# A change to a kernel

A Trainium2 kernel in raw Bass. Each change is traced through the code before it is run; then its result is given, and at the end why.

## The inputs

From the reference program:

~~~python
kernel_name = 'mk_sandwich_d1_jaxref_r4_669de5'
~~~

The reference program's inputs, by name, type and shape:

~~~text
L0_attn_x: float32 [1, 4096, 256]
L0_attn_w_qkv: float32 [256, 768]
L0_attn_b_qkv: float32 [768]
L0_attn_w_proj: float32 [256, 256]
L0_attn_b_proj: float32 [256]
L0_ffn_q_proj_w: float32 [128, 256]
L0_ffn_router_w: float32 [48, 128]
L0_ffn_aux_keys: float32 [1024, 128]
L0_ffn_aux_values: float32 [1024, 256]
L0_ffn_reliability_mask: float32 [1024]
L0_ffn_unc_w1: float32 [64, 256]
L0_ffn_unc_b1: float32 [64]
L0_ffn_unc_w2: float32 [1, 64]
L0_ffn_unc_b2: float32 [1]
L0_ffn_gate_w1: float32 []
L0_ffn_gate_bias: float32 []
~~~

## The kernel

This version passes the check below. Parts that the changes do not touch are left out, as marked.

~~~python
from contextlib import ExitStack
import concourse.bass as bass
from concourse import mybir
F32 = mybir.dt.float32
BF16 = mybir.dt.bfloat16
ALU = mybir.AluOpType
ACT = mybir.ActivationFunctionType
AX = mybir.AxisListType
P = 128
CH = 512
EPS = 1e-5
NB = 3
SLOT_Q = [0, 0, 1, 0, 1, 2]
SLOT_K = [0, 1, 0, 2, 1, 0]
TAKEN = -3.0e38
def sandwich_kernel(nc, x, w_qkv, b_qkv, w_proj, b_proj, q_proj_w, router_w, aux_keys, aux_values,
                    reliability_mask, unc_w1, unc_b1, unc_w2, unc_b2, gate_w1, gate_bias, out):
    _, T, C = x.shape
    H = 16
    D = C // H
    NT = T // P
    NC = T // CH
    TPC = CH // P
    CC = C // P
    BOT = q_proj_w.shape[0]
    RD = router_w.shape[0]
    N = aux_keys.shape[0]
    NV = N // P
    F1 = unc_w1.shape[0]
    SCALE = float(D) ** -0.5
    RSQ = float(RD) ** -0.5
    ROWS = 6 * D
    MROWS = 3
    KG = NT // 2
    AHEAD = 2
    PAIRS = NC // 2
    ITS = H * PAIRS
    LEAD = 6
    W3_LOADS = 14
    MASKROW = 64
    assert ROWS == 96 and C == 256 and T == 4096 and BOT == P and RD <= MASKROW and N == 1024
    x_t = x[0].rearrange("(t p) c -> p t c", p=P)
    out_t = out[0].rearrange("(t p) c -> p t c", p=P)
    parts_dram = nc.dram_tensor("qk_parts", (2, 3, C, T), BF16, kind="Internal").ap()
    with ExitStack() as ctx:
        def sb(name, shape, dt=F32):
            return ctx.enter_context(nc.sbuf_tensor(name, shape, dt))
        def sem(name):
            return ctx.enter_context(nc.semaphore(name))
        ps = ctx.enter_context(nc.psum_tensor("ps", [P, 8, CH], F32))
        x_sb = sb("x_sb", [P, NT, C])
        v_all = sb("v_all", [P, NT * C])
        attn = sb("attn", [P, NC * TPC * C + 8 * D])
        work = sb("work", [P, 8192])
        q_raw = sb("q_raw", [P, NB * T // 2])
        k_raw = sb("k_raw", [P, NB * T // 2])
        v_head = sb("v_head", [P, NB, NT, 32])
        o_sb = sb("o_sb", [P, CH])
        ident = sb("ident", [P, P])
        ident_bf = sb("ident_bf", [P, P], BF16)
        sel = sb("sel", [P, 2 * (D + 1)])
# ... lines 62 to 70 left out
        nm_parts = sb("nm_parts", [P, TPC, MROWS], BF16)
        rinv = sb("rinv", [P, TPC, 2])
        lead = sb("lead", [P, 1])
        q_stack = q_raw[:, :].bitcast(BF16).rearrange("p (b t) -> p b t", b=NB)
        k_stack = k_raw[:, :].bitcast(BF16).rearrange("p (b t) -> p b t", b=NB)
        v_rows = v_all[:, :].rearrange("p (t c) -> p t c", c=C)
        xn = work[:, 0:1024].rearrange("p (t c) -> p t c", t=TPC)
        wqkv = work[:, 2048:3584].rearrange("p (k n) -> p k n", k=CC)
        qk_f32 = k_raw[:, 0:4 * CH].rearrange("p (g t) -> p g t", g=4)
        qk_rest = k_raw[:, 4 * CH:8 * CH].rearrange("p (g t) -> p g t", g=4)
        qk_part = q_raw[:, 0:6 * CH].bitcast(BF16).rearrange("p (g r t) -> p g r t", g=4, r=3)
        bv = work[:, 3584:4096].rearrange("p (a c) -> p a c", a=2)
        bqk = work[:, 4096:4100]
        xnT = attn[:, 0:NC * CC * CH].rearrange("p (c k t) -> p c k t", c=NC, k=CC)
        v_src = [work[:, 1024 * b:1024 * (b + 1)].rearrange("p (k t) -> p k t", k=CC) for b in range(2)]
        probs = work[:, :].rearrange("p (r j t) -> p r j t", r=4, j=4)
        v_head_flat = v_head[:, :, :, :].rearrange("p b t d -> p (b t d)")
        stage_a = v_head_flat[:, 1024:2048].rearrange("p (t c) -> p t c", t=TPC)
        aT = v_head_flat[:, 2048:3072].rearrange("p (k t) -> p k t", k=CC)
        stage_h = work[:, 3072:4096].rearrange("p (t c) -> p t c", t=TPC)
        hT = work[:, 4096:5120].rearrange("p (k t) -> p k t", k=CC)
        queryT = work[:, 5120:5632]
# ... lines 93 to 98 left out
        picked = [v.rearrange("p (a n) -> p a n", a=2) for v in picked_flat]
        wts = [v.rearrange("p (a n) -> p a n", a=2) for v in wts_flat]
        sc_bank = [4, 6]
        values = k_raw[:, 2048:4096].rearrange("p (v c) -> p v c", v=NV)
        rkT = k_raw[:, 4096:5120]
        wproj = k_raw[:, 5120:5632].rearrange("p (k n) -> p k n", k=CC)
        bproj = k_raw[:, 5632:6144].rearrange("p (a c) -> p a c", a=2)
        keys = q_raw[:, 2048:3072].rearrange("p (v c) -> p v c", v=NV)
        keysT = q_raw[:, 3072:4096]
        qpw = q_raw[:, 4096:4352]
        qpT = q_raw[:, 4352:4608].rearrange("p (k n) -> p k n", k=CC)
        routw = q_raw[:, 4608:4736]
        routT = q_raw[:, 4736:4736 + RD]
        u1w = q_raw[:, 4800:5056]
        u1T = q_raw[:, 5056:5184].rearrange("p (k n) -> p k n", k=CC)
        ones = q_raw[:, 5184:5312]
        small = q_raw[:, 5312:5376]
        u1b, u2w, u2b, gw, gb = (small[:, i:i + 1] for i in range(5))
        lvs, lvm, lvr = (small[:, i:i + 1] for i in range(5, 8))
        nbias, wsum, wrec = (small[:, i:i + TPC] for i in range(8, 8 + 3 * TPC, TPC))
        lv, learned, gate, gtmp = (q_raw[:, i:i + NT] for i in range(5376, 5376 + 4 * NT, NT))
        top8 = q_raw[:, 5504:5536].rearrange("p (i e) -> p i e", i=TPC)
        o_mv = q_raw[:, 5536:5568].rearrange("p (b t s) -> p b t s", b=4, s=2)
        o_rstd, o_nmean, o_shift = (q_raw[:, i:i + 16].rearrange("p (b t) -> p b t", b=4) for i in range(5568, 5616, 16))
        wT = q_raw[:, 0:1024].rearrange("p (v t) -> p v t", v=NV)
        wT2 = q_raw[:, 0:1024].rearrange("p (a n) -> p a n", a=2)
        attn_h = attn[:, 8 * D:].rearrange("p (h t d) -> p h t d", h=H, t=NT)
        def agg_tile(n):
            return attn_h[:, :, bass.ds(n, 1), :].rearrange("p h a d -> p (h a) d")
# ... lines 128 to 131 left out
        consts = sem("consts")
# ... lines 133 to 139 left out
        xnT_ready = sem("xnT_ready")
        qk_ready = sem("qk_ready")
        f_ready = sem("f_ready")
        split_own = sem("split_own")
        two_parts = sem("two_parts")
        split_done = sem("split_done")
        parts_out = [sem(f"parts_out{g}") for g in range(4)]
        vsrc_ready = sem("vsrc_ready")
# ... lines 148 to 150 left out
        stack_in = [sem(f"stack_in{b}") for b in range(NB)]
        s_ready = sem("s_ready")
        exp_done = sem("exp_done")
# ... lines 154 to 157 left out
        vhead_ready = sem("vhead_ready")
        pv_done = sem("pv_done")
# ... lines 160 to 166 left out
        pool_passed = sem("pool_passed")
        pe_passed = sem("pe_passed")
# ... lines 169 to 176 left out
        aT_ready = sem("aT_ready")
# ... lines 178 to 216 left out
        CREDIT = {exp_done: 2, max_used: 2, pv_done: 4, o_evac: 1, comb_used: 1, nmparts_ready: 1, negmax_ready: 1,
# ... lines 218 to 223 left out
        def _(sp):
            for c in range(NC):
                sp.dma_start(x_sb[:, TPC * c:TPC * (c + 1), :], x_t[:, TPC * c:TPC * (c + 1), :]).then_inc(x_in[min(c, 2)], 16)
            with sp.Fori(0, NC) as c:
                for g in range(4):
                    sp.wait_ge(split_done, c * 4 + (g + 1 + CREDIT[split_done]))
                    dst = parts_dram[g // 2, :, (g % 2) * P:(g % 2 + 1) * P, bass.ds(c * CH, CH)]
                    sp.dma_start(dst.rearrange("r f t -> f r t"), qk_part[:, g, :, :]).then_inc(parts_out[g], 16)
            for g in range(4):
                sp.wait_ge(parts_out[g], 16 * (NC + 1))
            def load_stack(h, b):
                for s in range(6):
                    for stack, qk, part in ((k_stack, 1, SLOT_K[s]), (q_stack, 0, SLOT_Q[s])):
                        sp.dma_start(stack[D * s:D * (s + 1), b, 0:T], parts_dram[qk, part, bass.ds(h * D, D), :]
                                     ).then_inc(stack_in[b], 16)
            for b in range(NB):
                load_stack(b, b)
            with sp.Fori(1, H // NB) as r:
                for b in range(NB):
                    sp.wait_ge(pv_done, r * (NB * PAIRS * KG) + ((b - 2) * PAIRS * KG + CREDIT[pv_done]))
                    load_stack(r * NB + b, b)
            sp.wait_ge(pv_done, (H - 3) * PAIRS * KG + CREDIT[pv_done])
            load_stack(H - 1, (H - 1) % NB)
            sp.wait_ge(pv_done, (ITS - PAIRS) * KG + CREDIT[pv_done])
            sp.wait_ge(w3_init, 2)
            for dst, src in (
                (wproj, w_proj.rearrange("(k p) n -> p k n", p=P)),
# ... lines 251 to 272 left out
        def _(pool):
# ... lines 274 to 291 left out
            def powers(n, own, rs):
                pool.sem_inc(pool_passed, 1)
                pool.tensor_scalar(veps[:, 0:TPC], mv[:, 0:TPC, 1], EPS, None, ALU.add).then_inc(own, 1)
                pool.wait_ge(own, n)
                pool.tensor_tensor(rstd[:, 0:TPC], veps[:, 0:TPC], minus_half[:, 0:TPC], ALU.pow).then_inc(rs, 1)
            def x_powers(c):
                pool.wait_ge(st_done, c + 1)
                powers(c + 1, rstd_own, rstd_done)
            def third_part(c, g):
                pool.wait_ge(two_parts, c * 4 + (g + 1))
                pool.tensor_tensor(qk_part[:, g, 2, :], qk_rest[:, g, :], qk_part[:, g, 1, :],
                                   ALU.subtract).then_inc(split_done, 1)
            x_powers(0)
            x_powers(1)
            with pool.Fori(0, NC - 2) as c:
                third_part(c, 0)
                third_part(c, 1)
                x_powers(c + 2)
                third_part(c, 2)
                third_part(c, 3)
            with pool.Fori(NC - 2, NC) as c:
                for g in range(4):
                    third_part(c, g)
            pool.memset(sel[:], 0.0).then_inc(consts, 1)
            pool.memset(o_sb[:], 1.0).then_inc(consts, 1)
            pool.memset(v_head[:], 0.0).then_inc(consts, 1)
            pool.wait_ge(consts, 7)
            pool.memset(k_stack[ROWS:ROWS + MROWS, :, :], 1.0).then_inc(consts, 1)
            pool.wait_ge(consts, 8)
            pool.memset(v_head[:, :, :, D], 1.0).then_inc(consts, 1)
            pool.wait_ge(consts, 9)
            for j in range(4):
                half = sel[:, (j // 2) * (D + 1):(j // 2 + 1) * (D + 1)]
                pool.affine_select(out=half, in_=half, compare_op=ALU.not_equal, fill=1.0, base=-32 * j,
                                   pattern=[[-1, D + 1]], channel_multiplier=1).then_inc(consts, 1)
                pool.wait_ge(consts, 10 + j)
            def copy_v(h, b):
                pool.tensor_copy(v_head[:, b, :, 0:D], v_rows[:, :, bass.ds(h * D, D)]).then_inc(vhead_ready, 1)
            with pool.Fori(0, NC) as c:
                for j in range(2):
                    pool.wait_ge(v_evac, c * 2 + (j + 1 + CREDIT[v_evac]))
                    pair = v_rows[:, bass.ds(c * TPC + 2 * j, 2), :]
                    pool.tensor_tensor(pair, pair, bv, ALU.add).then_inc(v_biased, 1)
            pool.wait_ge(v_biased, 2 * NC)
            copy_v(0, 0)
            def split_max(mi):
                pool.wait_ge(negmax_ready, mi + 1 + CREDIT[negmax_ready])
                pool.wait_ge(mrow_ready, mi + CREDIT[mrow_ready])
                pool.sem_inc(pool_passed, 1)
                pool.tensor_copy(nm_parts[:, :, 0], negmax[:, :]).then_inc(pool_own, 1)
                pool.wait_ge(pool_own, mi * 4 + 1)
                pool.tensor_tensor(nm_rest[:, 0, :], negmax[:, :], nm_parts[:, :, 0], ALU.subtract).then_inc(pool_own, 1)
                pool.wait_ge(pool_own, mi * 4 + 2)
                pool.sem_inc(pool_passed, 1)
                pool.tensor_copy(nm_parts[:, :, 1], nm_rest[:, 0, :]).then_inc(pool_own, 1)
                pool.wait_ge(pool_own, mi * 4 + 3)
                pool.tensor_tensor(nm_rest[:, 1, :], nm_rest[:, 0, :], nm_parts[:, :, 1], ALU.subtract).then_inc(pool_own, 1)
                pool.wait_ge(pool_own, mi * 4 + 4)
                pool.sem_inc(pool_passed, 1)
                pool.tensor_copy(nm_parts[:, :, 2], nm_rest[:, 1, :]).then_inc(nmparts_ready, 1)
            with pool.Fori(0, AHEAD) as c:
                split_max(c)
            with pool.Fori(0, H // NB) as r:
                for b in range(NB):
                    pool.wait_ge(pv_done, r * (NB * PAIRS * KG) + (b * PAIRS * KG + CREDIT[pv_done]))
                    pool.sem_inc(pool_passed, 1)
                    copy_v(r * NB + (b + 1), (b + 1) % NB)
                    with pool.Fori(0, NC) as c:
                        split_max(r * (NB * NC) + c + (b * NC + AHEAD))
            pool.wait_ge(pv_done, (ITS - PAIRS) * KG + CREDIT[pv_done])
            pool.memset(rkT, 0.0).then_inc(w3_init, 1)
            pool.memset(ones, 1.0).then_inc(w3_init, 1)
            with pool.Fori(H * NC - NC + AHEAD, H * NC) as c:
                split_max(c)
# ... lines 366 to 372 left out
            def block_powers(c):
                for k in range(2):
                    pool.wait_ge(var_ready, c * 2 + (k + 1))
                    powers(c * 2 + (k + 1), pow_own, rs_ready)
# ... lines 377 to 415 left out
        def _(act):
            act.wait_ge(primed, 1)
            act.activation(lead[:, :], ident[:, 0:1], ACT.Copy)
            def move_xnT(c):
                act.wait_ge(t_ready, c + 1)
                act.activation(xnT[:, bass.ds(c, 1), :, :].rearrange("p a k t -> p (a k) t"), ps[:, 0:2, :],
                               ACT.Copy).then_inc(xnT_ready, 1)
            def evacuate_qk(c, g):
                act.wait_ge(qk_ready, c * 4 + (g + 1))
                act.wait_ge(split_done, c * 4 + (g + 1))
                act.wait_ge(parts_out[g], c * 16 + 16)
                act.activation(qk_f32[:, g, :], ps[:, 2 + g, :], ACT.Identity,
                               bias=bqk[:, g:g + 1]).then_inc(f_ready, 1)
                act.activation(qk_part[:, g, 0, :], ps[:, 2 + g, :], ACT.Identity,
                               bias=bqk[:, g:g + 1]).then_inc(f_ready, 1)
            move_xnT(0)
            act.wait_ge(w_in, 48)
# ... lines 433 to 439 left out
            def copy_xnT(c, b):
                act.wait_ge(v_ready, c * 2 + (CREDIT[v_ready] - 2))
                act.activation(v_src[b], xnT[:, bass.ds(c, 1), :, :].rearrange("p a k t -> p (a k) t"),
                               ACT.Copy).then_inc(vsrc_ready, 1)
            def evacuate_v(c):
                for j in range(2):
                    act.wait_ge(v_ready, c * 2 + (j + 1 + CREDIT[v_ready]))
                    act.activation(v_rows[:, bass.ds(c * TPC + 2 * j, 2), :],
                                   ps[:, 4 + j, :].rearrange("p (a c) -> p a c", a=2), ACT.Copy).then_inc(v_evac, 1)
# ... lines 449 to 455 left out
            evacuate_v(NC - 1)
            def move_max_row(b, c, n):
                act.wait_ge(mrow_ready, n + 1 + CREDIT[mrow_ready])
                act.activation(q_stack[ROWS:ROWS + MROWS, b, bass.ds(c * CH, CH)], ps[0:MROWS, 7, :],
                               ACT.Copy).then_inc(mrow_done, 1)
            def exponential(g, i, it):
                if i == 0:
                    act.wait_ge(pv_done, it * KG + (g + 1))
                act.wait_ge(s_ready, it * (4 * KG) + (4 * g + i + 1))
                act.activation(probs[:, g % 4, i, :], ps[:, 4 + i % 2, :], ACT.Exp, scale=SCALE).then_inc(exp_done, 1)
            def move_aT(c):
                act.wait_ge(aT_psum, c + 1 + CREDIT[aT_psum])
                act.wait_ge(y_psum, c * 2 + CREDIT[y_psum])
                act.activation(aT, ps[:, 0:2, :], ACT.Copy).then_inc(aT_ready, 1)
            def attend(it, next_row, move_after={}):
                for g in range(KG):
                    for i in range(4):
                        if g in (8, KG - 1) and i == 2 and next_row:
                            odd = g // (KG - 1)
                            move_max_row(next_row[0], next_row[1] + odd, it * 2 + (2 + odd))
                        if g or i >= 2:
                            exponential(g, i, it)
                    if g in move_after:
                        move_aT(move_after[g])
                if next_row:
                    exponential(0, 0, it + 1)
                    exponential(0, 1, it + 1)
                act.wait_ge(pv_done, it * KG + (KG + CREDIT[pv_done]))
                act.wait_ge(comb_ready, it + 1)
                act.activation(o_sb[:, :], ps[:, 6, :], ACT.Copy).then_inc(o_evac, 1)
            move_max_row(0, 0, 0)
            move_max_row(0, 1, 1)
            exponential(0, 0, 0)
            exponential(0, 1, 0)
            with act.Fori(0, H // NB) as r:
                for b in range(NB):
                    first = r * (NB * PAIRS) + b * PAIRS
                    with act.Fori(0, PAIRS - 1) as j:
                        attend(first + j, (b, j * 2 + 2))
                    attend(first + (PAIRS - 1), ((b + 1) % NB, 0))
            with act.Fori(0, PAIRS - 1) as j:
                attend(j + (H - 1) * PAIRS, (0, j * 2 + 2))
            attend(ITS - 1, None, {5: 0, 12: 1})
            def move_wT(c, i):
                n = c * TPC + i
                act.wait_ge(wT_psum, n + 1 + CREDIT[wT_psum])
                act.wait_ge(agg_psum, n + CREDIT[agg_psum])
                act.activation(wT2, ps[:, 0:2, :], ACT.Copy).then_inc(wT_ready, 1)
            def exponentials(c, i):
                n = c * TPC + i
# ... lines 506 to 509 left out
            def stage_block(c):
                act.wait_ge(h_ready, c + 1)
                act.wait_ge(hT_psum, c + CREDIT[hT_psum])
                act.activation(stage_h, v_rows[:, bass.ds(c * TPC, TPC), :], ACT.Copy).then_inc(stage_h_ready, 1)
# ... lines 514 to 549 left out
        def _(dve):
# ... lines 551 to 560 left out
            def x_tile(c, i):
                return x_sb[:, bass.ds(c * TPC + i, 1), :].rearrange("p a c -> p (a c)")
            def x_stats(c):
                tile_stats(lambda i: x_tile(c, i), c, st_own).then_inc(st_done, 1)
            def norm_chunk(c):
                dve.wait_ge(rstd_done, c + 1)
                for i in range(TPC):
                    dve.tensor_scalar(xn[:, i, :], x_tile(c, i), mv[:, i, 0:1], rstd[:, i:i + 1],
                                      ALU.subtract, ALU.mult).then_inc(xn_ready, 1)
            def split(c, g):
                f, rest, part = qk_f32[:, g, :], qk_rest[:, g, :], qk_part[:, g, :, :]
                dve.wait_ge(f_ready, c * 8 + (2 * (g + 1) + CREDIT[f_ready]))
                dve.tensor_tensor(rest, f, part[:, 0, :], ALU.subtract).then_inc(split_own, 1)
                dve.wait_ge(split_own, c * 4 + (g + 1))
                dve.tensor_copy(part[:, 1, :], rest).then_inc(two_parts, 1)
            dve.wait_ge(x_in[0], 16)
            x_stats(0)
            dve.wait_ge(primed, 1)
# ... lines 579 to 620 left out
            def h_tile(c, i):
                return v_rows[:, bass.ds(c * TPC + i, 1), :].rearrange("p a c -> p (a c)")
            def project_out(c):
                for j in range(2):
                    dve.wait_ge(y_psum, c * 2 + (j + 1 + CREDIT[y_psum]))
                    dve.tensor_tensor(v_rows[:, bass.ds(c * TPC + 2 * j, 2), :], ps[:, 2 + j, :].rearrange("p (a c) -> p a c", a=2),
                                      bproj, ALU.add).then_inc(y_evac, 1)
            def projected_stats(c):
                dve.wait_ge(y_evac, c * 2 + (2 + CREDIT[y_evac]))
                tile_stats(lambda i: h_tile(c, i), c * 7, y_own).then_inc(var_ready, 1)
# ... lines 631 to 639 left out
            def block_stats(c):
                dve.wait_ge(y_own, c * 7 + 3)
                tile_stats(lambda i: x_tile(c, i), c * 7 + 3, y_own).then_inc(var_ready, 1)
# ... lines 643 to 735 left out
            def step(sem_, n, ins):
                ins.then_inc(sem_, 1)
                dve.wait_ge(sem_, n)
# ... lines 739 to 779 left out
        def _(pe):
# ... lines 781 to 793 left out
            def xnT_block(c, k):
                return xnT[:, bass.ds(c, 1), k, :].rearrange("p a t -> p (a t)")
            def project_v(c, b, j):
                pe.wait_ge(vsrc_ready, c + 1)
                pe.wait_ge(v_evac, c * 2 + (j + 1))
                for a in range(2):
                    i = 2 * j + a
                    for k in range(CC):
                        last = pe.matmul(ps[:, 4 + j, C * a:C * (a + 1)], v_src[b][:, k, P * i:P * (i + 1)],
                                         wqkv[:, k, 2 * C:3 * C], start=(k == 0), stop=(k == CC - 1))
                last.then_inc(v_ready, 1)
# ... lines 805 to 821 left out
            def max_pair(k, mi, b1, c):
                pe.wait_ge(max_used, mi * 16 + (k + 1))
                for e in range(2):
                    last = pe.matmul(ps[:, 2 * (k % 2) + e, :], q_stack[0:ROWS, b1, bass.ds(c * CH + (k // 4) * P, P)],
                                     k_stack[0:ROWS, b1, CH * (2 * (k % 4) + e):CH * (2 * (k % 4) + e + 1)],
                                     start=True, stop=True)
                last.then_inc(m_ready, 1)
            def score(g, i, it, b, j):
                pe.wait_ge(exp_done, it * (4 * KG) + (4 * g + i + 1))
                tile = 2 * g + i % 2
                pe.matmul(ps[:, 4 + i % 2, :], k_stack[0:ROWS + MROWS, b, P * tile:P * (tile + 1)],
                          q_stack[0:ROWS + MROWS, b, bass.ds(j * (2 * CH) + (i // 2) * CH, CH)],
                          start=True, stop=True).then_inc(s_ready, 1)
            def weighted_values(g, it, b):
                pe.wait_ge(exp_done, it * (4 * KG) + (4 * g + 4 + CREDIT[exp_done]))
                if g == 0:
                    pe.wait_ge(o_evac, it + 1)
                for i in range(4):
                    last = pe.matmul(ps[32 * i:32 * i + 32, 6, :], v_head[:, b, 2 * g + i % 2, :], probs[:, g % 4, i, :],
                                     start=(g == 0), stop=(g == KG - 1))
                last.then_inc(pv_done, 1)
            def combine(it):
                pe.wait_ge(o_evac, it + 1)
                pe.wait_ge(comb_used, it + 1)
                for i in range(TPC):
                    last = pe.matmul(ps[:, 7, 64 * i:64 * i + 2 * (D + 1)], o_sb[:, P * i:P * (i + 1)], sel[:, :],
                                     start=True, stop=True)
                last.then_inc(comb_ready, 1)
            def max_row(n, combined):
                pe.wait_ge(nmparts_ready, n + 1 + CREDIT[nmparts_ready])
                pe.wait_ge(mrow_done, n + CREDIT[mrow_done])
                pe.wait_ge(comb_used, combined + CREDIT[comb_used])
                for i in range(TPC):
                    last = pe.matmul(ps[0:MROWS, 7, P * i:P * (i + 1)], nm_parts[:, i, :], ident_bf[:, :],
                                     start=True, stop=True)
                last.then_inc(mrow_ready, 1)
            def first_scores(it, b, j):
                pe.wait_ge(mrow_done, it * 2 + (1 + CREDIT[mrow_done]))
                score(0, 0, it, b, j)
                score(0, 1, it, b, j)
            def attend(it, b, j, ahead, following, extra={}):
                for g in range(KG):
                    if g:
                        score(g, 0, it, b, j)
                        score(g, 1, it, b, j)
                        weighted_values(g - 1, it, b)
                    else:
                        pe.wait_ge(mrow_done, it * 2 + (2 + CREDIT[mrow_done]))
                    score(g, 2, it, b, j)
                    score(g, 3, it, b, j)
                    for p in (LEAD + 2 * g, LEAD + 2 * g + 1):
                        if p // 16 < len(ahead):
                            max_pair(p % 16, it * 2 + (AHEAD + p // 16), *ahead[p // 16])
                    if g == 1:
                        combine(it)
                    if g in (7, KG - 2) and following:
                        max_row(it * 2 + (AHEAD + g // (KG - 2)), it + 1)
                    if g in extra:
                        extra[g]()
                if following:
                    first_scores(it + 1, *following)
                weighted_values(KG - 1, it, b)
            pe.wait_ge(stack_in[0], 16 * 12)
            with pe.Fori(0, AHEAD) as c:
                for k in range(16):
                    max_pair(k, c, 0, c)
                    if k % 4 == 1:
                        project_v(c * 2 + (NC // 2 + k // 8), k // 8, k // 4 % 2)
            max_row(0, 0)
            for k in range(LEAD):
                max_pair(k, AHEAD, 0, AHEAD)
            max_row(1, 0)
            pe.wait_ge(vhead_ready, 1)
            first_scores(0, 0, 0)
            with pe.Fori(0, H // NB) as r:
                for b in range(NB):
                    first = r * (NB * PAIRS) + b * PAIRS
                    b1 = (b + 1) % NB
                    pe.wait_ge(vhead_ready, r * NB + (b + 1))
                    pe.sem_inc(pe_passed, 1)
                    with pe.Fori(0, PAIRS - 2) as j:
                        attend(first + j, b, j, [(b, j * 2 + c) for c in (2, 3, 4)], (b, j + 1))
                    pe.wait_ge(stack_in[b1], (r + 1 + (b + 1) // NB) * (16 * 12))
                    attend(first + (PAIRS - 2), b, PAIRS - 2, [(b, NC - 2), (b, NC - 1), (b1, 0)], (b, PAIRS - 1))
                    attend(first + (PAIRS - 1), b, PAIRS - 1, [(b1, 0), (b1, 1), (b1, 2)], (b1, 0))
            def transpose_weights():
                pe.wait_ge(w3_in, 16 * W3_LOADS)
                pe.wait_ge(max_used, H * NC * 16 + CREDIT[max_used])
                for v in range(NV):
                    pe.transpose(ps[:, v // 4, P * (v % 4):P * (v % 4 + 1)], keys[:, v, :], ident[:, :])
                for k in range(CC):
                    pe.transpose(ps[:, 2, P * k:P * (k + 1)], qpw[:, P * k:P * (k + 1)], ident[:, :])
                    pe.transpose(ps[:, 2, 3 * P + F1 * k:3 * P + F1 * (k + 1)], u1w[0:F1, P * k:P * (k + 1)],
                                 ident[0:F1, 0:F1])
                pe.transpose(ps[:, 2, 2 * P:2 * P + RD], routw[0:RD, :], ident[0:RD, 0:RD]).then_inc(w3_t, 1)
            def route_keys():
                pe.wait_ge(w3_e, 4)
# ... lines 919 to 921 left out
            def attn_transpose(c):
                pe.wait_ge(stage_a_ready, c + 1)
                transpose_chunk(stage_a, aT_psum)
            def project_out(c, j):
                pe.wait_ge(aT_ready, c + 1)
                pe.wait_ge(y_evac, c * 2 + (j + 1))
                for a in range(2):
                    i = 2 * j + a
                    for k in range(CC):
                        last = pe.matmul(ps[:, 2 + j, C * a:C * (a + 1)], aT[:, k, P * i:P * (i + 1)], wproj[:, k, :],
                                         start=(k == 0), stop=(k == CC - 1))
                last.then_inc(y_psum, 1)
            def first_transpose():
                pe.wait_ge(w3_e, 6)
                attn_transpose(0)
            first = (H - 1) * PAIRS
            pe.wait_ge(vhead_ready, H)
            with pe.Fori(0, PAIRS - 2) as j:
                attend(j + first, 0, j, [(0, j * 2 + c) for c in (2, 3, 4)], (0, j + 1))
            attend(ITS - 2, 0, PAIRS - 2, [(0, NC - 2), (0, NC - 1)], (0, PAIRS - 1))
            attend(ITS - 1, 0, PAIRS - 1, [], None,
                   {1: transpose_weights, 3: route_keys, 5: first_transpose, 7: lambda: project_out(0, 0),
# ... lines 944 to 1011 left out
INPUTS = ["L0_attn_x", "L0_attn_w_qkv", "L0_attn_b_qkv", "L0_attn_w_proj", "L0_attn_b_proj", "L0_ffn_q_proj_w",
          "L0_ffn_router_w", "L0_ffn_aux_keys", "L0_ffn_aux_values", "L0_ffn_reliability_mask", "L0_ffn_unc_w1",
          "L0_ffn_unc_b1", "L0_ffn_unc_w2", "L0_ffn_unc_b2", "L0_ffn_gate_w1", "L0_ffn_gate_bias"]
def kernel(**inputs):
# ... lines 1016 to 1020 left out
    for name in INPUTS:
        a = np.ascontiguousarray(inputs[name])
        arrays[name] = a
        args.append(nc.dram_tensor(name, a.shape, mybir.dt.from_np(a.dtype), kind="ExternalInput").ap())
    shape = arrays["L0_attn_x"].shape
    args.append(nc.dram_tensor("out", shape, F32, kind="ExternalOutput").ap())
# ... lines 1027 to 1030 left out
~~~

## The check

Each version is built for the chip and then run in the instruction-level simulator with its race detector on. The run must end, and the outputs must be finite and agree with the reference within bounds. A version can fail by a data race, a semaphore race, a deadlock, NaN or inf, wrong values, a read of memory that it has not written, or a refusal by the build. The simulator fills memory that was never written with NaN and refuses most reads of bytes that still belong to an earlier tile. The race detector takes semaphore waits and drains, with what follows from them, as order. Queue order serves between TensorE's matmuls and transposes, except in the row-tile case below; on another engine it does not order a compute instruction's write after an earlier compute instruction's read, whatever the distance. It also counts as data races, when nothing orders them, two engines on one PSUM bank and 32-partition quadrant, reads included; two matmuls from different row tiles of one tiling mode into one bank and quadrant; and two Pool instructions in which different Q7 cores both read or both write the same 16 partitions, the cores being counted from each operand's start partition. A wait on an engine's compute instruction covers its earlier compute instructions. Most reads of SBUF or PSUM bytes last written under another tensor's name are refused, padding included.

## Change 1, to the kernel above

~~~diff
--- before.py
+++ after.py
@@ -3,15 +3,18 @@
 from concourse import mybir
 F32 = mybir.dt.float32
 BF16 = mybir.dt.bfloat16
+F32R = mybir.dt.float32r
 ALU = mybir.AluOpType
 ACT = mybir.ActivationFunctionType
 AX = mybir.AxisListType
 P = 128
 CH = 512
 EPS = 1e-5
-NB = 3
-SLOT_Q = [0, 0, 1, 0, 1, 2]
-SLOT_K = [0, 1, 0, 2, 1, 0]
+NB = 2
+HALF = 64
+SLOT_ROW = [0, 16, 48, 64, 80, 96]
+SLOT_Q = [0, 0, 1, 0, 0, 1]
+SLOT_K = [0, 1, 0, 0, 1, 0]
 TAKEN = -3.0e38
 def sandwich_kernel(nc, x, w_qkv, b_qkv, w_proj, b_proj, q_proj_w, router_w, aux_keys, aux_values,
                     reliability_mask, unc_w1, unc_b1, unc_w2, unc_b2, gate_w1, gate_bias, out):
@@ -29,8 +32,10 @@
     F1 = unc_w1.shape[0]
     SCALE = float(D) ** -0.5
     RSQ = float(RD) ** -0.5
-    ROWS = 6 * D
+    ROWS = 3 * D
+    MROW = 2 * D
     MROWS = 3
+    LOADS = 2 * len(SLOT_ROW)
     KG = NT // 2
     AHEAD = 2
     PAIRS = NC // 2
@@ -38,10 +43,10 @@
     LEAD = 6
     W3_LOADS = 14
     MASKROW = 64
-    assert ROWS == 96 and C == 256 and T == 4096 and BOT == P and RD <= MASKROW and N == 1024
+    assert D == 16 and H % NB == 0 and C == 256 and T == 4096 and BOT == P and RD <= MASKROW and N == 1024
     x_t = x[0].rearrange("(t p) c -> p t c", p=P)
     out_t = out[0].rearrange("(t p) c -> p t c", p=P)
-    parts_dram = nc.dram_tensor("qk_parts", (2, 3, C, T), BF16, kind="Internal").ap()
+    parts_dram = nc.dram_tensor("qk_parts", (2, 2, C, T), F32, kind="Internal").ap()
     with ExitStack() as ctx:
         def sb(name, shape, dt=F32):
             return ctx.enter_context(nc.sbuf_tensor(name, shape, dt))
@@ -51,10 +56,16 @@
         x_sb = sb("x_sb", [P, NT, C])
         v_all = sb("v_all", [P, NT * C])
         attn = sb("attn", [P, NC * TPC * C + 8 * D])
-        work = sb("work", [P, 8192])
-        q_raw = sb("q_raw", [P, NB * T // 2])
-        k_raw = sb("k_raw", [P, NB * T // 2])
+        work = sb("work", [P, 6656])
+        q_at = nc.sbuf_base
+        q_stack = sb("q_stack", [P, NB, T], F32R)
+        k_at = nc.sbuf_base
+        k_stack = sb("k_stack", [P, NB, T], F32R)
+        q_raw = nc.alloc_sbuf_tensor_at("q_raw", [P, NB * T], F32, offset=q_at)
+        k_raw = nc.alloc_sbuf_tensor_at("k_raw", [P, NB * T], F32, offset=k_at)
+        qk_part = nc.alloc_sbuf_tensor_at("qk_part", [P, 4, 2, CH], F32, offset=q_at)
         v_head = sb("v_head", [P, NB, NT, 32])
+        aT = sb("aT", [P, CC, CH])
         o_sb = sb("o_sb", [P, CH])
         ident = sb("ident", [P, P])
         ident_bf = sb("ident_bf", [P, P], BF16)
@@ -71,22 +82,17 @@
         nm_parts = sb("nm_parts", [P, TPC, MROWS], BF16)
         rinv = sb("rinv", [P, TPC, 2])
         lead = sb("lead", [P, 1])
-        q_stack = q_raw[:, :].bitcast(BF16).rearrange("p (b t) -> p b t", b=NB)
-        k_stack = k_raw[:, :].bitcast(BF16).rearrange("p (b t) -> p b t", b=NB)
         v_rows = v_all[:, :].rearrange("p (t c) -> p t c", c=C)
         xn = work[:, 0:1024].rearrange("p (t c) -> p t c", t=TPC)
         wqkv = work[:, 2048:3584].rearrange("p (k n) -> p k n", k=CC)
         qk_f32 = k_raw[:, 0:4 * CH].rearrange("p (g t) -> p g t", g=4)
-        qk_rest = k_raw[:, 4 * CH:8 * CH].rearrange("p (g t) -> p g t", g=4)
-        qk_part = q_raw[:, 0:6 * CH].bitcast(BF16).rearrange("p (g r t) -> p g r t", g=4, r=3)
         bv = work[:, 3584:4096].rearrange("p (a c) -> p a c", a=2)
         bqk = work[:, 4096:4100]
         xnT = attn[:, 0:NC * CC * CH].rearrange("p (c k t) -> p c k t", c=NC, k=CC)
         v_src = [work[:, 1024 * b:1024 * (b + 1)].rearrange("p (k t) -> p k t", k=CC) for b in range(2)]
-        probs = work[:, :].rearrange("p (r j t) -> p r j t", r=4, j=4)
+        probs = work[:, 0:2 * 4 * CH].rearrange("p (r j t) -> p r j t", r=2, j=4)
         v_head_flat = v_head[:, :, :, :].rearrange("p b t d -> p (b t d)")
         stage_a = v_head_flat[:, 1024:2048].rearrange("p (t c) -> p t c", t=TPC)
-        aT = v_head_flat[:, 2048:3072].rearrange("p (k t) -> p k t", k=CC)
         stage_h = work[:, 3072:4096].rearrange("p (t c) -> p t c", t=TPC)
         hT = work[:, 4096:5120].rearrange("p (k t) -> p k t", k=CC)
         queryT = work[:, 5120:5632]
@@ -99,27 +105,27 @@
         picked = [v.rearrange("p (a n) -> p a n", a=2) for v in picked_flat]
         wts = [v.rearrange("p (a n) -> p a n", a=2) for v in wts_flat]
         sc_bank = [4, 6]
-        values = k_raw[:, 2048:4096].rearrange("p (v c) -> p v c", v=NV)
-        rkT = k_raw[:, 4096:5120]
-        wproj = k_raw[:, 5120:5632].rearrange("p (k n) -> p k n", k=CC)
-        bproj = k_raw[:, 5632:6144].rearrange("p (a c) -> p a c", a=2)
-        keys = q_raw[:, 2048:3072].rearrange("p (v c) -> p v c", v=NV)
-        keysT = q_raw[:, 3072:4096]
-        qpw = q_raw[:, 4096:4352]
-        qpT = q_raw[:, 4352:4608].rearrange("p (k n) -> p k n", k=CC)
-        routw = q_raw[:, 4608:4736]
-        routT = q_raw[:, 4736:4736 + RD]
-        u1w = q_raw[:, 4800:5056]
-        u1T = q_raw[:, 5056:5184].rearrange("p (k n) -> p k n", k=CC)
-        ones = q_raw[:, 5184:5312]
-        small = q_raw[:, 5312:5376]
+        values = k_raw[:, 4096:6144].rearrange("p (v c) -> p v c", v=NV)
+        rkT = k_raw[:, 6144:7168]
+        wproj = k_raw[:, 7168:7680].rearrange("p (k n) -> p k n", k=CC)
+        bproj = k_raw[:, 7680:8192].rearrange("p (a c) -> p a c", a=2)
+        keys = q_raw[:, 4096:5120].rearrange("p (v c) -> p v c", v=NV)
+        keysT = q_raw[:, 5120:6144]
+        qpw = q_raw[:, 6144:6400]
+        qpT = q_raw[:, 6400:6656].rearrange("p (k n) -> p k n", k=CC)
+        routw = q_raw[:, 6656:6784]
+        routT = q_raw[:, 6784:6784 + RD]
+        u1w = q_raw[:, 6848:7104]
+        u1T = q_raw[:, 7104:7232].rearrange("p (k n) -> p k n", k=CC)
+        ones = q_raw[:, 7232:7360]
+        small = q_raw[:, 7360:7424]
         u1b, u2w, u2b, gw, gb = (small[:, i:i + 1] for i in range(5))
         lvs, lvm, lvr = (small[:, i:i + 1] for i in range(5, 8))
         nbias, wsum, wrec = (small[:, i:i + TPC] for i in range(8, 8 + 3 * TPC, TPC))
-        lv, learned, gate, gtmp = (q_raw[:, i:i + NT] for i in range(5376, 5376 + 4 * NT, NT))
-        top8 = q_raw[:, 5504:5536].rearrange("p (i e) -> p i e", i=TPC)
-        o_mv = q_raw[:, 5536:5568].rearrange("p (b t s) -> p b t s", b=4, s=2)
-        o_rstd, o_nmean, o_shift = (q_raw[:, i:i + 16].rearrange("p (b t) -> p b t", b=4) for i in range(5568, 5616, 16))
+        lv, learned, gate, gtmp = (q_raw[:, i:i + NT] for i in range(7424, 7424 + 4 * NT, NT))
+        top8 = q_raw[:, 7552:7584].rearrange("p (i e) -> p i e", i=TPC)
+        o_mv = q_raw[:, 7584:7616].rearrange("p (b t s) -> p b t s", b=4, s=2)
+        o_rstd, o_nmean, o_shift = (q_raw[:, i:i + 16].rearrange("p (b t) -> p b t", b=4) for i in range(7616, 7664, 16))
         wT = q_raw[:, 0:1024].rearrange("p (v t) -> p v t", v=NV)
         wT2 = q_raw[:, 0:1024].rearrange("p (a n) -> p a n", a=2)
         attn_h = attn[:, 8 * D:].rearrange("p (h t d) -> p h t d", h=H, t=NT)
@@ -140,8 +146,7 @@
         xnT_ready = sem("xnT_ready")
         qk_ready = sem("qk_ready")
         f_ready = sem("f_ready")
-        split_own = sem("split_own")
-        two_parts = sem("two_parts")
+        rows_set = sem("rows_set")
         split_done = sem("split_done")
         parts_out = [sem(f"parts_out{g}") for g in range(4)]
         vsrc_ready = sem("vsrc_ready")
@@ -232,18 +237,16 @@
             for g in range(4):
                 sp.wait_ge(parts_out[g], 16 * (NC + 1))
             def load_stack(h, b):
-                for s in range(6):
-                    for stack, qk, part in ((k_stack, 1, SLOT_K[s]), (q_stack, 0, SLOT_Q[s])):
-                        sp.dma_start(stack[D * s:D * (s + 1), b, 0:T], parts_dram[qk, part, bass.ds(h * D, D), :]
+                for row, pq, pk in zip(SLOT_ROW, SLOT_Q, SLOT_K):
+                    for stack, qk, part in ((k_stack, 1, pk), (q_stack, 0, pq)):
+                        sp.dma_start(stack[row:row + D, b, 0:T].bitcast(F32), parts_dram[qk, part, bass.ds(h * D, D), :]
                                      ).then_inc(stack_in[b], 16)
-            for b in range(NB):
-                load_stack(b, b)
+            load_stack(0, 1)
+            load_stack(1, 0)
             with sp.Fori(1, H // NB) as r:
-                for b in range(NB):
-                    sp.wait_ge(pv_done, r * (NB * PAIRS * KG) + ((b - 2) * PAIRS * KG + CREDIT[pv_done]))
-                    load_stack(r * NB + b, b)
-            sp.wait_ge(pv_done, (H - 3) * PAIRS * KG + CREDIT[pv_done])
-            load_stack(H - 1, (H - 1) % NB)
+                for u in range(NB):
+                    sp.wait_ge(pv_done, r * (NB * PAIRS * KG) + ((u - 1) * PAIRS * KG + CREDIT[pv_done]))
+                    load_stack(r * NB + u, 1 - u)
             sp.wait_ge(pv_done, (ITS - PAIRS) * KG + CREDIT[pv_done])
             sp.wait_ge(w3_init, 2)
             for dst, src in (
@@ -297,34 +300,25 @@
             def x_powers(c):
                 pool.wait_ge(st_done, c + 1)
                 powers(c + 1, rstd_own, rstd_done)
-            def third_part(c, g):
-                pool.wait_ge(two_parts, c * 4 + (g + 1))
-                pool.tensor_tensor(qk_part[:, g, 2, :], qk_rest[:, g, :], qk_part[:, g, 1, :],
-                                   ALU.subtract).then_inc(split_done, 1)
-            x_powers(0)
-            x_powers(1)
-            with pool.Fori(0, NC - 2) as c:
-                third_part(c, 0)
-                third_part(c, 1)
-                x_powers(c + 2)
-                third_part(c, 2)
-                third_part(c, 3)
-            with pool.Fori(NC - 2, NC) as c:
-                for g in range(4):
-                    third_part(c, g)
+            with pool.Fori(0, NC) as c:
+                x_powers(c)
             pool.memset(sel[:], 0.0).then_inc(consts, 1)
             pool.memset(o_sb[:], 1.0).then_inc(consts, 1)
             pool.memset(v_head[:], 0.0).then_inc(consts, 1)
             pool.wait_ge(consts, 7)
-            pool.memset(k_stack[ROWS:ROWS + MROWS, :, :], 1.0).then_inc(consts, 1)
+            pool.memset(v_head[:, :, :, D], 1.0).then_inc(consts, 1)
             pool.wait_ge(consts, 8)
-            pool.memset(v_head[:, :, :, D], 1.0).then_inc(consts, 1)
-            pool.wait_ge(consts, 9)
             for j in range(4):
                 half = sel[:, (j // 2) * (D + 1):(j // 2 + 1) * (D + 1)]
                 pool.affine_select(out=half, in_=half, compare_op=ALU.not_equal, fill=1.0, base=-32 * j,
                                    pattern=[[-1, D + 1]], channel_multiplier=1).then_inc(consts, 1)
-                pool.wait_ge(consts, 10 + j)
+                pool.wait_ge(consts, 9 + j)
+            pool.wait_ge(split_done, 4 * NC + CREDIT[split_done])
+            pool.memset(k_stack[MROW:MROW + D, :, :].bitcast(F32), 1.0).then_inc(rows_set, 1)
+            for g in range(4):
+                pool.wait_ge(parts_out[g], 16 * (NC + 1))
+            pool.memset(q_stack[MROW:MROW + D, :, :].bitcast(F32), 0.0).then_inc(rows_set, 1)
+            pool.wait_ge(rows_set, 2)
             def copy_v(h, b):
                 pool.tensor_copy(v_head[:, b, :, 0:D], v_rows[:, :, bass.ds(h * D, D)]).then_inc(vhead_ready, 1)
             with pool.Fori(0, NC) as c:
@@ -333,7 +327,7 @@
                     pair = v_rows[:, bass.ds(c * TPC + 2 * j, 2), :]
                     pool.tensor_tensor(pair, pair, bv, ALU.add).then_inc(v_biased, 1)
             pool.wait_ge(v_biased, 2 * NC)
-            copy_v(0, 0)
+            copy_v(0, 1)
             def split_max(mi):
                 pool.wait_ge(negmax_ready, mi + 1 + CREDIT[negmax_ready])
                 pool.wait_ge(mrow_ready, mi + CREDIT[mrow_ready])
@@ -351,13 +345,16 @@
                 pool.tensor_copy(nm_parts[:, :, 2], nm_rest[:, 1, :]).then_inc(nmparts_ready, 1)
             with pool.Fori(0, AHEAD) as c:
                 split_max(c)
-            with pool.Fori(0, H // NB) as r:
-                for b in range(NB):
-                    pool.wait_ge(pv_done, r * (NB * PAIRS * KG) + (b * PAIRS * KG + CREDIT[pv_done]))
-                    pool.sem_inc(pool_passed, 1)
-                    copy_v(r * NB + (b + 1), (b + 1) % NB)
-                    with pool.Fori(0, NC) as c:
-                        split_max(r * (NB * NC) + c + (b * NC + AHEAD))
+            def next_head(h, b):
+                pool.wait_ge(pv_done, h * (PAIRS * KG) + CREDIT[pv_done])
+                pool.sem_inc(pool_passed, 1)
+                copy_v(h + 1, 1 - b)
+                with pool.Fori(0, NC) as c:
+                    split_max(h * NC + c + AHEAD)
+            with pool.Fori(0, H // NB - 1) as r:
+                next_head(r * NB, 1)
+                next_head(r * NB + 1, 0)
+            next_head(H - 2, 1)
             pool.wait_ge(pv_done, (ITS - PAIRS) * KG + CREDIT[pv_done])
             pool.memset(rkT, 0.0).then_inc(w3_init, 1)
             pool.memset(ones, 1.0).then_inc(w3_init, 1)
@@ -426,7 +423,7 @@
                 act.wait_ge(parts_out[g], c * 16 + 16)
                 act.activation(qk_f32[:, g, :], ps[:, 2 + g, :], ACT.Identity,
                                bias=bqk[:, g:g + 1]).then_inc(f_ready, 1)
-                act.activation(qk_part[:, g, 0, :], ps[:, 2 + g, :], ACT.Identity,
+                act.activation(qk_part[:, g, 0, :].bitcast(F32R), ps[:, 2 + g, :], ACT.Identity,
                                bias=bqk[:, g:g + 1]).then_inc(f_ready, 1)
             move_xnT(0)
             act.wait_ge(w_in, 48)
@@ -456,17 +453,17 @@
             evacuate_v(NC - 1)
             def move_max_row(b, c, n):
                 act.wait_ge(mrow_ready, n + 1 + CREDIT[mrow_ready])
-                act.activation(q_stack[ROWS:ROWS + MROWS, b, bass.ds(c * CH, CH)], ps[0:MROWS, 7, :],
+                act.activation(q_stack[MROW:MROW + MROWS, b, bass.ds(c * CH, CH)], ps[0:MROWS, 7, :],
                                ACT.Copy).then_inc(mrow_done, 1)
             def exponential(g, i, it):
                 if i == 0:
-                    act.wait_ge(pv_done, it * KG + (g + 1))
+                    act.wait_ge(pv_done, it * KG + (g - 1 + CREDIT[pv_done]))
                 act.wait_ge(s_ready, it * (4 * KG) + (4 * g + i + 1))
-                act.activation(probs[:, g % 4, i, :], ps[:, 4 + i % 2, :], ACT.Exp, scale=SCALE).then_inc(exp_done, 1)
+                act.activation(probs[:, g % 2, i, :], ps[:, 4 + i % 2, :], ACT.Exp, scale=SCALE).then_inc(exp_done, 1)
             def move_aT(c):
                 act.wait_ge(aT_psum, c + 1 + CREDIT[aT_psum])
                 act.wait_ge(y_psum, c * 2 + CREDIT[y_psum])
-                act.activation(aT, ps[:, 0:2, :], ACT.Copy).then_inc(aT_ready, 1)
+                act.activation(aT[:, :, :], ps[:, 0:2, :], ACT.Copy).then_inc(aT_ready, 1)
             def attend(it, next_row, move_after={}):
                 for g in range(KG):
                     for i in range(4):
@@ -483,16 +480,19 @@
                 act.wait_ge(pv_done, it * KG + (KG + CREDIT[pv_done]))
                 act.wait_ge(comb_ready, it + 1)
                 act.activation(o_sb[:, :], ps[:, 6, :], ACT.Copy).then_inc(o_evac, 1)
-            move_max_row(0, 0, 0)
-            move_max_row(0, 1, 1)
+            act.wait_ge(rows_set, 2)
+            move_max_row(1, 0, 0)
+            move_max_row(1, 1, 1)
             exponential(0, 0, 0)
             exponential(0, 1, 0)
-            with act.Fori(0, H // NB) as r:
-                for b in range(NB):
-                    first = r * (NB * PAIRS) + b * PAIRS
-                    with act.Fori(0, PAIRS - 1) as j:
-                        attend(first + j, (b, j * 2 + 2))
-                    attend(first + (PAIRS - 1), ((b + 1) % NB, 0))
+            def attend_head(h, b):
+                with act.Fori(0, PAIRS - 1) as j:
+                    attend(h * PAIRS + j, (b, j * 2 + 2))
+                attend(h * PAIRS + (PAIRS - 1), (1 - b, 0))
+            with act.Fori(0, H // NB - 1) as r:
+                attend_head(r * NB, 1)
+                attend_head(r * NB + 1, 0)
+            attend_head(H - 2, 1)
             with act.Fori(0, PAIRS - 1) as j:
                 attend(j + (H - 1) * PAIRS, (0, j * 2 + 2))
             attend(ITS - 1, None, {5: 0, 12: 1})
@@ -568,11 +568,9 @@
                     dve.tensor_scalar(xn[:, i, :], x_tile(c, i), mv[:, i, 0:1], rstd[:, i:i + 1],
                                       ALU.subtract, ALU.mult).then_inc(xn_ready, 1)
             def split(c, g):
-                f, rest, part = qk_f32[:, g, :], qk_rest[:, g, :], qk_part[:, g, :, :]
                 dve.wait_ge(f_ready, c * 8 + (2 * (g + 1) + CREDIT[f_ready]))
-                dve.tensor_tensor(rest, f, part[:, 0, :], ALU.subtract).then_inc(split_own, 1)
-                dve.wait_ge(split_own, c * 4 + (g + 1))
-                dve.tensor_copy(part[:, 1, :], rest).then_inc(two_parts, 1)
+                dve.tensor_tensor(qk_part[:, g, 1, :].bitcast(F32R), qk_f32[:, g, :], qk_part[:, g, 0, :],
+                                  ALU.subtract).then_inc(split_done, 1)
             dve.wait_ge(x_in[0], 16)
             x_stats(0)
             dve.wait_ge(primed, 1)
@@ -822,22 +820,23 @@
             def max_pair(k, mi, b1, c):
                 pe.wait_ge(max_used, mi * 16 + (k + 1))
                 for e in range(2):
-                    last = pe.matmul(ps[:, 2 * (k % 2) + e, :], q_stack[0:ROWS, b1, bass.ds(c * CH + (k // 4) * P, P)],
-                                     k_stack[0:ROWS, b1, CH * (2 * (k % 4) + e):CH * (2 * (k % 4) + e + 1)],
+                    last = pe.matmul(ps[:, 2 * (k % 2) + e, :],
+                                     q_stack[HALF:HALF + ROWS, b1, c * CH + (k // 4) * P:c * CH + (k // 4 + 1) * P],
+                                     k_stack[HALF:HALF + ROWS, b1, CH * (2 * (k % 4) + e):CH * (2 * (k % 4) + e + 1)],
                                      start=True, stop=True)
                 last.then_inc(m_ready, 1)
             def score(g, i, it, b, j):
                 pe.wait_ge(exp_done, it * (4 * KG) + (4 * g + i + 1))
                 tile = 2 * g + i % 2
-                pe.matmul(ps[:, 4 + i % 2, :], k_stack[0:ROWS + MROWS, b, P * tile:P * (tile + 1)],
-                          q_stack[0:ROWS + MROWS, b, bass.ds(j * (2 * CH) + (i // 2) * CH, CH)],
-                          start=True, stop=True).then_inc(s_ready, 1)
+                at = j * (2 * CH) + (i // 2) * CH
+                pe.matmul(ps[:, 4 + i % 2, :], k_stack[0:HALF, b, P * tile:P * (tile + 1)],
+                          q_stack[0:HALF, b, at:at + CH], start=True, stop=True).then_inc(s_ready, 1)
             def weighted_values(g, it, b):
                 pe.wait_ge(exp_done, it * (4 * KG) + (4 * g + 4 + CREDIT[exp_done]))
                 if g == 0:
                     pe.wait_ge(o_evac, it + 1)
                 for i in range(4):
-                    last = pe.matmul(ps[32 * i:32 * i + 32, 6, :], v_head[:, b, 2 * g + i % 2, :], probs[:, g % 4, i, :],
+                    last = pe.matmul(ps[32 * i:32 * i + 32, 6, :], v_head[:, b, 2 * g + i % 2, :], probs[:, g % 2, i, :],
                                      start=(g == 0), stop=(g == KG - 1))
                 last.then_inc(pv_done, 1)
             def combine(it):
@@ -860,18 +859,21 @@
                 score(0, 0, it, b, j)
                 score(0, 1, it, b, j)
             def attend(it, b, j, ahead, following, extra={}):
+                def max_ahead(p):
+                    if p // 16 < len(ahead):
+                        max_pair(p % 16, it * 2 + (AHEAD + p // 16), *ahead[p // 16])
                 for g in range(KG):
                     if g:
                         score(g, 0, it, b, j)
+                        max_ahead(LEAD + 2 * g)
                         score(g, 1, it, b, j)
                         weighted_values(g - 1, it, b)
                     else:
                         pe.wait_ge(mrow_done, it * 2 + (2 + CREDIT[mrow_done]))
+                        max_ahead(LEAD + 2 * g)
                     score(g, 2, it, b, j)
+                    max_ahead(LEAD + 2 * g + 1)
                     score(g, 3, it, b, j)
-                    for p in (LEAD + 2 * g, LEAD + 2 * g + 1):
-                        if p // 16 < len(ahead):
-                            max_pair(p % 16, it * 2 + (AHEAD + p // 16), *ahead[p // 16])
                     if g == 1:
                         combine(it)
                     if g in (7, KG - 2) and following:
@@ -881,29 +883,35 @@
                 if following:
                     first_scores(it + 1, *following)
                 weighted_values(KG - 1, it, b)
-            pe.wait_ge(stack_in[0], 16 * 12)
-            with pe.Fori(0, AHEAD) as c:
+            def attend_head(h, b):
+                first = h * PAIRS
+                pe.wait_ge(vhead_ready, h + 1)
+                pe.sem_inc(pe_passed, 1)
+                for j in range(PAIRS - 2):
+                    attend(first + j, b, j, [(b, j * 2 + c) for c in (2, 3, 4)], (b, j + 1))
+                return first
+            def next_loaded(h, b, n):
+                first = attend_head(h, b)
+                pe.wait_ge(stack_in[1 - b], n * (16 * LOADS))
+                attend(first + (PAIRS - 2), b, PAIRS - 2, [(b, NC - 2), (b, NC - 1), (1 - b, 0)], (b, PAIRS - 1))
+                attend(first + (PAIRS - 1), b, PAIRS - 1, [(1 - b, 0), (1 - b, 1), (1 - b, 2)], (1 - b, 0))
+            pe.wait_ge(stack_in[1], 16 * LOADS)
+            for c in range(AHEAD):
                 for k in range(16):
-                    max_pair(k, c, 0, c)
+                    max_pair(k, c, 1, c)
                     if k % 4 == 1:
                         project_v(c * 2 + (NC // 2 + k // 8), k // 8, k // 4 % 2)
             max_row(0, 0)
             for k in range(LEAD):
-                max_pair(k, AHEAD, 0, AHEAD)
+                max_pair(k, AHEAD, 1, AHEAD)
             max_row(1, 0)
             pe.wait_ge(vhead_ready, 1)
-            first_scores(0, 0, 0)
-            with pe.Fori(0, H // NB) as r:
-                for b in range(NB):
-                    first = r * (NB * PAIRS) + b * PAIRS
-                    b1 = (b + 1) % NB
-                    pe.wait_ge(vhead_ready, r * NB + (b + 1))
-                    pe.sem_inc(pe_passed, 1)
-                    with pe.Fori(0, PAIRS - 2) as j:
-                        attend(first + j, b, j, [(b, j * 2 + c) for c in (2, 3, 4)], (b, j + 1))
-                    pe.wait_ge(stack_in[b1], (r + 1 + (b + 1) // NB) * (16 * 12))
-                    attend(first + (PAIRS - 2), b, PAIRS - 2, [(b, NC - 2), (b, NC - 1), (b1, 0)], (b, PAIRS - 1))
-                    attend(first + (PAIRS - 1), b, PAIRS - 1, [(b1, 0), (b1, 1), (b1, 2)], (b1, 0))
+            pe.wait_ge(rows_set, 2)
+            first_scores(0, 1, 0)
+            with pe.Fori(0, H // NB - 1) as r:
+                next_loaded(r * NB, 1, r + 1)
+                next_loaded(r * NB + 1, 0, r + 2)
+            next_loaded(H - 2, 1, H // NB)
             def transpose_weights():
                 pe.wait_ge(w3_in, 16 * W3_LOADS)
                 pe.wait_ge(max_used, H * NC * 16 + CREDIT[max_used])
@@ -934,10 +942,7 @@
             def first_transpose():
                 pe.wait_ge(w3_e, 6)
                 attn_transpose(0)
-            first = (H - 1) * PAIRS
-            pe.wait_ge(vhead_ready, H)
-            with pe.Fori(0, PAIRS - 2) as j:
-                attend(j + first, 0, j, [(0, j * 2 + c) for c in (2, 3, 4)], (0, j + 1))
+            attend_head(H - 1, 0)
             attend(ITS - 2, 0, PAIRS - 2, [(0, NC - 2), (0, NC - 1)], (0, PAIRS - 1))
             attend(ITS - 1, 0, PAIRS - 1, [], None,
                    {1: transpose_weights, 3: route_keys, 5: first_transpose, 7: lambda: project_out(0, 0),
~~~

### Trace

**1. The diff, in order.**
- Constants: NB 3→2, row slots 0, 16, 48, 64, 80, 96, ROWS 48, MROW 32, LOADS 12.
- Memory: `parts_dram` becomes two F32 parts. `work` shrinks to 6656. `q_stack`/`k_stack` become F32R tensors, with `q_raw`, `k_raw`, `qk_part` placed over them. `aT` is its own tensor, `probs` has 2 slots, and the late views move to columns ≥4096.
- Semaphores: `rows_set` replaces `split_own` and `two_parts`. DVE now increments `split_done`.
- SP: two-buffer loads, head 0 in buffer 1.
- Pool: third part gone, `consts` renumbered, two row memsets, `next_head`.
- ACT: F32R high part, maxima to rows 32–34, new `pv_done` offset, `rows_set` wait.
- DVE: one subtract per group.
- PE: row halves 0–63 and 64–111, max pairs interleaved with scores, loops partly unrolled.

**2. Space.** Bytes per partition: x_sb, v_all, q, k at 32768 each = 131072; attn 33280; work 26624; v_head 8192; aT 4096; o_sb 2048; ident 512; ident_bf 256; sel 136. Sum 206216, against about 212992 in the Trainium skill's SBUF page. The small tensors of lines 62 to 70 are left out, so the total cannot be formed. About 6.6 KiB is left for them.

**3. Are all operand rows written under their own name?** Score reads `k_stack[0:HALF, ...]`. Slots fill 0–31 and 48–63; `k_stack[MROW:MROW + D, :, :]` and its q twin fill 32–47. Max reads 64–111, filled by slots 64, 80, 96. DMAs and memsets go through the `q_stack`/`k_stack` names. Rows 35–47 give 1·0. Slots pair (0,0), (0,1), (1,0), the three wanted products, in both halves.

**4. The early split.** ACT writes `qk_f32` and `qk_part[:, g, 0, :]`. DVE waits `f_ready`, c=0, g=0: 2+credit, then writes part 1 and increments `split_done`. SP waits c*4+g+1+credit, so it sees both parts. Can ACT overwrite too soon? `act.wait_ge(split_done, ...)` covers the DVE read and `parts_out[g]` the DMA. Shapes are [128,2,512] on both sides of the store. At c=7, g=3 SP has seen all 32 splits.
Priming is left out, so who gives the `split_done` credit is not shown.

**5. First loads and row memsets.** `qk_part` is 4·2·512 = 4096 words, exactly q buffer 0; `qk_f32` lies in k buffer 0. SP loads after every `parts_out`. Pool's k memset waits `split_done` 32+credit, and its q memset waits `parts_out`. SP writes other rows, so there is no overlap. ACT's `act.wait_ge(rows_set, 2)` orders its row writes and PE's orders the first score.
Do these memsets, starting at partition 32, clash with the later Pool memsets of `rkT` and `ones` from partition 0, on other Q7 cores? `pool.wait_ge(rows_set, 2)` lies between.

**6. x_powers back to back.** Could Pool overwrite `rstd` or `veps` while they are read? `pool.wait_ge(st_done, c + 1)` comes from DVE's `x_stats(c)`, which refills `mv`. `norm_chunk(c-1)` reads `mv` and waits `rstd_done`, so it must come before. The loop order is in left-out lines; `mv` is indexed 0:TPC in both, which leaves no other order that is right. Removing the `two_parts` waits removes nothing this needs.

**7. Counts of `consts`.** 7 is the same. The k memset has left the count, so the select waits are 9..12 against 10..13. PE's use of `sel` and `o_sb` is behind `vhead_ready`, after them. Any unseen wait on `consts` cannot be checked.

**8. Stack rotation.** Loads: head 0→1, head 1→0. r=1, u=0 waits 128−64+credit, head 0 finished, loads head 2 into buffer 1. u=1 waits 128+credit, head 1 finished, loads head 3 into 0. r=7: heads 14, 15. PE: head 0 waits `stack_in[0]` ≥192; head 1 waits `stack_in[1]` ≥384; head 14 waits `stack_in[0]` ≥1536. Eight loads of 192 per buffer agree. A load comes after the PE wait on the previous one, since it needs a later `pv_done`. No cycle: head h+1's load needs head h−1 only.

**9. v_head.** `copy_v(0, 1)`; `next_head(h, b)` waits h*64+credit and writes 1−b, last used by head h−1. Seven turns of two plus head 14 give 15 copies; split maxima run 2..121, then 122..127.
`stage_a` now sits on head 14's buffer instead of head 13's. Its writer is left out, but its content needs head 15's combined output, which follows head 14's PE reads. Ordered by data.

**10. Two probs slots.** `pv_done` ≥ it*16+g−1+4 means groups through g−2 are finished. Slot g%2 was last read by g−2. With KG=16 the parity carries over: g=0 needs the previous g=14. PE issues `weighted_values(14)` before `first_scores(it+1)`, so no deadlock. At the last iteration ACT waits all 16 before anything later in its stream; `stage_h`, over slot 1, is written by ACT afterwards. `bv` at 3584 was in slot 1 before also; its Pool reads precede `vhead_ready`, on which the scores depend.

**11. Row tiles.** Scores use rows 0–63, max pairs rows 64–111: two row tiles of one mode. Banks: scores 4 and 5, maxima 0 to 3. The skill's PSUM page warns only for the same bank. `project_v` uses banks 4 and 5 with all 128 rows, but `first_scores` waits `mrow_done`, which ACT gives after `evacuate_v`.

**12. Interleaving.** Pair p keeps its place against `combine` (after 8, 9) and `max_row`. Pair 8 now precedes `weighted_values(0)`; it needs pair 6 consumed by DVE. Does that consumption need this iteration's values? Pool's dependence is on `pv_done` of the former head only, and `combine(it)` still follows pair 9. `row_max` itself is left out; nothing printed forms a cycle.

**13. Late data.** Loads wait for head 14; head 15 uses buffer 0, columns 0–4095. The moved views run 4096–7664 and 4096–8192, buffer 1. `wT` remains in buffer 0, as late as before. Column offsets in PE's new slices are plain Python integers: j, c and PAIRS−1 are unrolled.
`pe_passed` gains a sixteenth increment; no printed line waits on it.

**14. Operand legality.** Stores and loads are F32 to F32, the loads through bitcast, so no HWDGE cast arises; the skill's DMA page says a float32r destination otherwise casts. ACT and DVE write F32R in SBUF. Starts 0, 32, 64 are on quadrant bounds; 48 is a DMA start only. Whether the builder objects to F32R operands loaded by an F32 DMA the Trainium skill does not say.

**15. Forecast.** No printed line gives a fault. The riskiest new access is the Pool memset of rows 32–47 over former staging bytes, closed by the `split_done` and `parts_out` waits and then `rows_set`. What remains doubtful is space for the small tensors and builder rules on F32R. A pass is expected.

Verdict before the run: it passes the check (chance of passing: 70 in 100).

### Result

The version passed the check. It also gave the right result on a Trainium2 chip.

## Why change 1 passed

A near version read memory that it had not written, or went out of bounds:

~~~text
RuntimeError: Attempt to read data for sbuf tensor qk_high_52 (id: 15) accessed memory that's potentially conflicting with
  - qk_part_51 (line 66, 
~~~

From that version to this one (the hunks that bear on the fault; 2 others are left out):

~~~diff
--- before.py
+++ after.py
@@ -64,6 +64,5 @@
         q_raw = nc.alloc_sbuf_tensor_at("q_raw", [P, NB * T], F32, offset=q_at)
         k_raw = nc.alloc_sbuf_tensor_at("k_raw", [P, NB * T], F32, offset=k_at)
-        qk_part = nc.alloc_sbuf_tensor_at("qk_part", [P, 4, 2, CH], F32R, offset=q_at)
-        qk_high = nc.alloc_sbuf_tensor_at("qk_high", [P, 4, 2, CH], F32, offset=q_at)
+        qk_part = nc.alloc_sbuf_tensor_at("qk_part", [P, 4, 2, CH], F32, offset=q_at)
         v_head = sb("v_head", [P, NB, NT, 32])
         aT = sb("aT", [P, CC, CH])
@@ -235,5 +234,5 @@
                     sp.wait_ge(split_done, c * 4 + (g + 1 + CREDIT[split_done]))
                     dst = parts_dram[g // 2, :, (g % 2) * P:(g % 2 + 1) * P, bass.ds(c * CH, CH)]
-                    sp.dma_start(dst.rearrange("r f t -> f r t"), qk_high[:, g, :, :]).then_inc(parts_out[g], 16)
+                    sp.dma_start(dst.rearrange("r f t -> f r t"), qk_part[:, g, :, :]).then_inc(parts_out[g], 16)
             for g in range(4):
                 sp.wait_ge(parts_out[g], 16 * (NC + 1))
@@ -426,5 +424,5 @@
                 act.activation(qk_f32[:, g, :], ps[:, 2 + g, :], ACT.Identity,
                                bias=bqk[:, g:g + 1]).then_inc(f_ready, 1)
-                act.activation(qk_part[:, g, 0, :], ps[:, 2 + g, :], ACT.Identity,
+                act.activation(qk_part[:, g, 0, :].bitcast(F32R), ps[:, 2 + g, :], ACT.Identity,
                                bias=bqk[:, g:g + 1]).then_inc(f_ready, 1)
             move_xnT(0)
@@ -572,5 +570,5 @@
             def split(c, g):
                 dve.wait_ge(f_ready, c * 8 + (2 * (g + 1) + CREDIT[f_ready]))
-                dve.tensor_tensor(qk_part[:, g, 1, :], qk_f32[:, g, :], qk_high[:, g, 0, :],
+                dve.tensor_tensor(qk_part[:, g, 1, :].bitcast(F32R), qk_f32[:, g, :], qk_part[:, g, 0, :],
                                   ALU.subtract).then_inc(split_done, 1)
             dve.wait_ge(x_in[0], 16)
~~~

The place most easily broken is the staging of the high and low parts. ACT writes `qk_part[:, g, 0, :].bitcast(F32R)`, DVE writes `qk_part[:, g, 1, :].bitcast(F32R)`, and both DVE's subtract and SP's store read `qk_part` as F32. What keeps it right is `qk_part = nc.alloc_sbuf_tensor_at("qk_part", [P, 4, 2, CH], F32, offset=q_at)`: one tensor name, with the dtype changed by a bitcast of that name.

The near version allocated two names at `q_at`: `qk_part` as F32R for the writes and `qk_high` as F32 for the reads. Its message refuses a read of `qk_high` because the bytes conflict with `qk_part`. The reader is likely DVE's `qk_high[:, g, 0, :]` operand, which comes before SP's store of the same group; the message does not say which. The waits on `f_ready` and `split_done` order the bytes in time, but do not change the name they were written under.

The rule comes from the check's text: most reads of bytes last written under another tensor's name are refused. The message agrees with it.

The stacks keep it too. Loads and row memsets use `q_stack` or `k_stack` with `.bitcast(F32)`, and the matmuls read those names. The refusal is the simulator's; no run of the near version on a chip is shown.

The trace in hindsight. The forecast was right. Step 3 decided it for the stacks, since their writers use the names that the matmuls read. Step 4 shows writers and readers of `qk_part` under one name, but tests only their order in time, so the fault of the near version is met without being named.

Step 12 is false in "Pool's dependence is on `pv_done` of the former head only": `split_max` also waits on `negmax_ready` and `mrow_ready`.

Steps 6, 9 and 12 rest partly on left-out lines: DVE's loop order, the writer of `stage_a`, and `row_max`. Step 2's total lacks the small tensors.

The result settles the open doubts: the space suffices, the builder accepts the F32R operands, and the priming of `split_done` and the unseen waits on `consts` hold.

To carry over. When a change lays raw buffers over typed ones and alters a dtype, list for each staged byte the tensor name of its last writer and of each reader. A bitcast keeps the name, while a second allocation at the same offset does not.
